# A change to a kernel

A Trainium2 kernel in raw Bass. Each change is traced through the code before it is run; then its result is given, and at the end why.

## The inputs

From the reference program:

~~~python
kernel_name = 'mk_prb_d1_jaxref_r4_f7dfc9'
_drawn_inputs = setup_inputs
def setup_inputs(seed: int=0):
    np.random.seed(seed)
    _w = jnp.asarray
    def _L0_attn_setup():
        import jax, jax.numpy as jnp
        import numpy as np
        B, S, D, H = (2, 512, 512, 16)
        HD = D // H
        def _alibi_slopes(num_heads):
            ratio = 2.0 ** (-8.0 / num_heads)
            return ratio ** jnp.arange(1, num_heads + 1, dtype=jnp.float32)
        key = jax.random.key(seed)
        ks = jax.random.split(key, 9)
        sd = 1.0 / np.sqrt(D)
        inp = {'x': jax.random.normal(ks[0], (B, S, D), dtype=jnp.float32)}
        for i, name in enumerate(['Wq', 'Wk', 'Wv', 'Wo']):
            inp[name] = jax.random.normal(ks[1 + i], (D, D), dtype=jnp.float32) * sd
        for i, name in enumerate(['bq', 'bk', 'bv', 'bo']):
            inp[name] = jax.random.normal(ks[5 + i], (D,), dtype=jnp.float32) * 0.02
        return inp
    _L0_attn_in = _L0_attn_setup()
    def _L0_ffn_setup():
        import jax, jax.numpy as jnp
        import numpy as np
        E = 8
        TOP_K = 2
        D = 512
        F_E = 2048 // E
        EPS = 1e-06
        SCALE = E / TOP_K
        key = jax.random.key(seed)
        ks = jax.random.split(key, 6)
        B, S = (2, 512)
        std = 0.02
        return {'hidden_states': jax.random.normal(ks[0], (B, S, D), jnp.float32), 'router_w': jax.random.normal(ks[1], (E, D), jnp.float32) * std, 'norm_w': jnp.ones((D,), jnp.float32), 'gate_w': jax.random.normal(ks[2], (E, D, F_E), jnp.float32) * std, 'up_w': jax.random.normal(ks[3], (E, D, F_E), jnp.float32) * std, 'down_w': jax.random.normal(ks[4], (E, F_E, D), jnp.float32) * std}
    _L0_ffn_in = _L0_ffn_setup()
    _d = {'L0_attn_x': _L0_attn_in['x'], 'L0_attn_Wq': _L0_attn_in['Wq'], 'L0_attn_bq': _L0_attn_in['bq'], 'L0_attn_Wk': _L0_attn_in['Wk'], 'L0_attn_bk': _L0_attn_in['bk'], 'L0_attn_Wv': _L0_attn_in['Wv'], 'L0_attn_bv': _L0_attn_in['bv'], 'L0_attn_Wo': _L0_attn_in['Wo'], 'L0_attn_bo': _L0_attn_in['bo'], 'L0_ffn_router_w': _L0_ffn_in['router_w'], 'L0_ffn_norm_w': _L0_ffn_in['norm_w'], 'L0_ffn_gate_w': _L0_ffn_in['gate_w'], 'L0_ffn_up_w': _L0_ffn_in['up_w'], 'L0_ffn_down_w': _L0_ffn_in['down_w']}
    _x0 = _d['L0_attn_x']
    _d['L0_attn_x'] = jax.random.normal(jax.random.fold_in(jax.random.key(seed), 1), (2, 2048, 512), dtype=_x0.dtype)
    del _x0
    return _d
def setup_inputs(seed=0):
    import zlib
    import numpy as np
    out = dict(_drawn_inputs(seed))
    spreads = {'L0_ffn_norm_w': (1.0, 0.2)}
    factors = {'L0_attn_bq': 8.0, 'L0_attn_bk': 8.0, 'L0_attn_bv': 3.213, 'L0_attn_bo': 3.144}
    for name, (base, spread) in spreads.items():
        noise = np.random.default_rng([zlib.crc32(name.encode()), seed]).standard_normal(out[name].shape)
        drawn = base * np.exp(spread * noise) if base else spread * noise
        out[name] = jnp.asarray(drawn.astype(out[name].dtype))
    for name, factor in factors.items():
        out[name] = (out[name] * factor).astype(out[name].dtype)
    return out
~~~

## The kernel

This version passes the check below. Parts that the changes do not touch are left out, as marked.

~~~python
import collections
import itertools
from contextlib import ExitStack
import concourse.bass as bass
from concourse import mybir
F32 = mybir.dt.float32
F32R = mybir.dt.float32r
BF16 = mybir.dt.bfloat16
I32 = mybir.dt.int32
U32 = mybir.dt.uint32
ACT = mybir.ActivationFunctionType
ALU = mybir.AluOpType
AX = mybir.AxisListType
P = 128
B, S, D, H = 2, 2048, 512, 16
HD = D // H
E, TOP_K = 8, 2
F = 2048 // E
T = B * S
TT = T // P
QT = S // P
KD = D // P
KF = F // P
CH = 512
TPC = CH // P
NCH = T // CH
G = D // P
HPG = P // HD
NH = B * H
NMT = (TOP_K * T + E * (P - 1)) // P
# ... lines 31 to 35 left out
def score_units():
    def whole(qc, kt):
        return [(qc, kt, CH * qc, CH, 0)]
    def from_diagonal(qc, i, at):
        return (qc, TPC * qc + i, CH * qc + P * i, CH - P * i, at)
    units = []
    for a in range(0, S // CH, 2):
        b = a + 1
        units += [whole(a, kt) for kt in range(TPC * a + 1)] + [[from_diagonal(a, 3, 0), from_diagonal(a, 1, P)], whole(b, 0)]
        units += [[from_diagonal(a, 2, 0), from_diagonal(b, 2, CH // 2)]]
        units += [whole(b, kt) for kt in range(1, TPC * b + 1)] + [[from_diagonal(b, 3, 0), from_diagonal(b, 1, P)]]
    assert TPC == 4
    return units
S_UNITS = score_units()
NS = len(S_UNITS)
M_WIDE = 512
M_PARTS = S // M_WIDE
# ... lines 53 to 57 left out
def masked_count(h, u):
    diagonal = [bool(s_diagonals(v)) for v in range(NS)]
# ... lines 60 to 67 left out
    return k0 + w == (qt + 1) * P
LAST_UNIT = [max(u for u in range(NS) for part in S_UNITS[u] if part[0] == qc) for qc in range(S // CH)]
KIND = "PPWPPPPPPWPPPPQPPPWPPQPQPPWPPWQPPP"
ORDER = ("SMMMVVVMVMMVLSSMVMLLSMVMMVOVSLMSMVSLSMLMLVSMSMVSLMLMLVMMOVSMSSVMMSVMVMDOSLMVLLSVSMVSVMSMVSMMVSMVMSLD"
         "LVSLMLLVMDLSMVSMMSSVMSVLSVXWVSLVLLDSOVSVLLS")
# ... lines 73 to 78 stand in the diff
S_BANK = [u % S_BUFS for u in range(NS - 1)] + [1]
def attend_order():
    units = {"S": list(range(NS)), "M": list(range(NM)), "V": list(range(NS)), "X": [0], "W": [0],
             "L": [u for u in range(NS) if KIND[u] == "P"], "D": [u for u in range(NS) if KIND[u] == "Q"],
             "O": list(range(S // CH))}
    order, seen = [], collections.Counter()
    for kind in ORDER:
        at = seen[kind] - BACK.get(kind, 0)
        order.append((kind, units[kind][at], int(at < 0)))
        seen[kind] += 1
# ... lines 89 to 99 stand in the diff
def units_between(u):
    return next(d for d in range(1, NS + 1) if P_SLOT[(u - d) % NS] == P_SLOT[u])
PV_START = max(units_between(u) for u in range(NS))
VS = 3 * HD
UW = 2 * P
NU = T // UW
IW = H * S // P
# ... lines 107 to 126 left out
class Links:
    def __init__(self, eng, sem):
        self.eng, self.sem, self.base, self.n = eng, sem, 0, 0
    def __call__(self, ins):
        self.issue(ins)
        self.settle()
    def issue(self, ins):
        self.n += 1
        ins.then_inc(self.sem, 1)
    def settle(self):
        self.eng.wait_ge(self.sem, self.base + self.n)
def attention_and_experts(nc, x, Wq, bq, Wk, bk, Wv, bv, Wo, bo, rwT, nw, gate_w, up_w, down_w,
                          cst, rows, alibi, spread, token_pairs, no_pairs, no_rows, out):
    with ExitStack() as top:
        def dram(name, shape, dt):
            return nc.dram_tensor(name, shape, dt).ap()
        q_hi_d, q_lo_d = dram("q_hi_d", [B, D, S], F32), dram("q_lo_d", [B, D, S], F32)
        k_hi_d, k_lo_d = dram("k_hi_d", [B, D, S], F32), dram("k_lo_d", [B, D, S], F32)
        ctx_d = dram("ctx_d", [B * D, S], F32)
        weight_sums_d = dram("weight_sums_d", [NH, S], F32)
        inverse_d = dram("inverse_d", [2, NH, S], F32)
        bias_d = dram("bias_d", [2, H, S], F32)
        xn_d = dram("xn_d", [T + P, D], F32)
        list_d = dram("list_d", [NMT * P, 2], I32)
        v_d = dram("v_d", [B, H, P, QT * VS], F32)
        def sb(ctx, name, shape, dt):
            return ctx.enter_context(nc.sbuf_tensor(name, shape, dt))
        def ps(ctx, name, shape, dt=F32):
            return ctx.enter_context(nc.psum_tensor(name, shape, dt))
        def sem(ctx, name):
            return ctx.enter_context(nc.semaphore(name))
# ... lines 158 to 165 left out
        with ExitStack() as held:
            gu_at = nc.sbuf_base
            gu_raw = sb(held, "gu_raw", [P, E, KD, 2 * F], F32)
            w_lo = nc.alloc_sbuf_tensor_at("gu_lo", [P, E, KD, 2 * F], F32R, offset=gu_at)
            pairs = sb(held, "pairs", [P, TT, TOP_K, 2], I32)
            k_at = nc.sbuf_base
            k_last = sb(held, "k_last", [P, S], F32R)
            q_at = nc.sbuf_base
            q_last = sb(held, "q_last", [P, S], F32R)
            v_at = nc.sbuf_base
            v_last = sb(held, "v_last", [P, QT, VS], F32R)
            inv_at = nc.sbuf_base
            inv_st = sb(held, "inv_st", [2 * NH, S], F32R)
            tile_rows = sb(held, "tile_rows", [P, ROWS_RING], I32)
            stored = [sem(held, f"stored{r}") for r in range(X_RING)]
            rows_ready = sem(held, "rows_ready")
            xg_loaded = [sem(held, f"xg_loaded{p}") for p in range(2)]
            w_down_loaded = sem(held, "w_down_loaded")
            def at(name, offset, shape, dt):
                return nc.alloc_sbuf_tensor_at(name, shape, dt, offset=offset)[tuple(slice(None) for _ in shape)]
            wo_raw, wo_lo = (at(name, k_at, [P, G, D], dt) for name, dt in (("wo_raw", F32), ("wo_lo", F32R)))
            wo_hi = at("wo_hi", q_at, [P, G, D], F32R)
            spread_raw = at("spread_raw", q_at, [2 * NH, D], F32)
            inv = at("inv", v_at, [P, IW], F32)
            inv_hi, inv_lo = (at(name, v_at + 4 * IW * a, [P, IW], F32R) for a, name in ((1, "inv_hi"), (2, "inv_lo")))
            spread_r = at("spread_r", v_at + 4 * IW * 3, [2 * NH, D], F32R)
            xg = [at(f"xg{p}", v_at + 4 * (IW + D * p), [P, D], F32) for p in range(2)]
            with ExitStack() as early:
                k_st, q_st, k_slot, q_slot = [], [], [], []
                for r in range(HEADS_RING - 1):
                    k_slot.append(nc.sbuf_base)
                    k_st.append(sb(early, f"k_st{r}", [P, S], F32R))
                    q_slot.append(nc.sbuf_base)
                    q_st.append(sb(early, f"q_st{r}", [P, S], F32R))
                values_at = nc.sbuf_base
                v_split = [sb(early, f"v_split{r}", [P, QT, VS], F32R) for r in range(HEADS_RING - 1)]
# ... lines 202 to 207 left out
                st_loaded = [sem(early, f"st_loaded{r}") for r in range(HEADS_RING)]
                v_loaded = [sem(early, f"v_loaded{r}") for r in range(HEADS_RING)]
# ... lines 210 to 221 left out
def project(nc, sb, ps, sem, t):
# ... lines 223 to 239 left out
    with ExitStack() as ctx:
# ... lines 241 to 323 left out
        def _(sp):
# ... lines 325 to 344 left out
            sp.dma_start(al_raw[:, :], t["alibi"].rearrange("h (a n) -> (h a) n", n=CH)).then_inc(al_loaded, 16)
# ... lines 346 to 353 left out
            def load_slot(n, r):
                for p in range(QK_RING):
                    sp.wait_ge(qk_stored[p], 32 + 32 * 2 * G // QK_RING * (NCH // B))
# ... lines 357 to 361 left out
            def chunk(c, par, load, last=False, slot=()):
# ... lines 363 to 380 left out
                if last:
                    for p in range(2):
                        sp.wait_ge(v_stored[p], 16 + 16 * NCH // B // 2)
# ... lines 384 to 399 left out
        def _(pool):
            def w_low(w):
                pool.wait_ge(w_hi_done, w + 1)
                nc.gpsimd.tensor_tensor(w_lo[:, w], w_from[w][:, :, :], w_hi[w][:, :, :].bitcast(F32),
                                        ALU.subtract).then_inc(w_split, 1)
# ... lines 405 to 412 left out
            nc.gpsimd.tensor_tensor(al[:, 1], al_raw[:, :], al[:, 0].bitcast(F32), ALU.subtract).then_inc(al_ready, 1)
# ... lines 414 to 426 left out
            def v_low(c, par, j):
                pool.wait_ge(v_high_ready, TPC * c + j + 1)
                nc.gpsimd.tensor_tensor(v_rows[:, par, :, j, 2 * HD:VS], v_raw[:, j].rearrange("p (h w) -> p h w", h=H),
                                        v_rows[:, par, :, j, 0:HD].bitcast(F32), ALU.subtract).then_inc(v_low_ready, 1)
# ... lines 431 to 445 left out
        def _(act):
            def w_high(w):
                act.wait_ge(w_raw_loaded[w], 16)
                nc.scalar.activation(w_hi[w][:, :, :], w_from[w][:, :, :], ACT.Copy).then_inc(w_hi_done, 1)
# ... lines 450 to 461 left out
            def x_high(c, par, k, first=False):
                act.wait_ge(xt_ready, KD * c + k + 1)
                nc.scalar.activation(x_hi[par][:, k], turned_x(k, first), ACT.Copy).then_inc(xh_ready, 1)
# ... lines 465 to 469 left out
            def v_high(c, par, j):
# ... lines 471 to 473 left out
                nc.scalar.activation(v_rows[:, par, :, j, 0:HD], v_raw[:, j].rearrange("p (h w) -> p h w", h=H),
                                     ACT.Copy).then_inc(v_high_ready, 1)
# ... lines 476 to 509 left out
        def _(dve):
# ... lines 511 to 530 left out
            def normalise(c, par):
                dve.wait_ge(sd_ready, c + 1)
                inverse_root(rstd[:, :], ve[:, :], sd[:, :])
                for j in range(TPC):
                    nc.vector.tensor_scalar(xs[par][:, j], xs[par][:, j], mv[:, j, 0:1], rstd[:, j:j + 1],
                                            ALU.subtract, ALU.mult).then_inc(xn_ready, 1)
# ... lines 537 to 542 left out
            def x_low(c, par, k, first=False):
                dve.wait_ge(xh_ready, KD * c + k + 1)
                nc.vector.tensor_tensor(x_lo[par][:, k], turned_x(k, first), x_hi[par][:, k].bitcast(F32),
                                        ALU.subtract).then_inc(xl_ready, 1)
            def qk_low(c, g):
                dve.wait_ge(qk_hi_ready, 2 * G * c + g + 1)
                nc.vector.scalar_tensor_tensor(qk_lo[:, g % QK_RING], pj[:, g % BANKS], b_col[:, g // G, g % G:g % G + 1],
                                               qk_hi[:, g % QK_RING].bitcast(F32), ALU.add,
                                               ALU.subtract).then_inc(pj_used, 1)
# ... lines 552 to 594 left out
            nc.vector.tensor_tensor(rw[:, :, E:2 * E], rw_raw[:, :, :], rw[:, :, 0:E].bitcast(F32),
                                    ALU.subtract).then_inc(rw_ready, 1)
            router_scale(0, 0)
            def take_maximum(m):
# ... lines 599 to 601 left out
                scores, top = first_bank(m)[:, 0:w], m_part[:, part, qt:qt + 1]
# ... lines 603 to 606 left out
                else:
                    nc.vector.tensor_reduce(top, scores, AX.X, ALU.max).then_inc(m_taken, 1)
# ... lines 609 to 612 left out
            def maxima_rows():
                dve.wait_ge(m_scored, NM + 1)
                step(nc.vector.tensor_copy(m_rows[:, 0], mp[0:QT, 0:P]))
                nc.vector.tensor_tensor(m_rows[:, 1], mp[0:QT, 0:P], m_rows[:, 0].bitcast(F32),
                                        ALU.subtract).then_inc(m_rows_ready, 1)
# ... lines 618 to 662 left out
        def _(pe):
# ... lines 664 to 682 left out
            def tile(c, g, pairs, maxima=()):
# ... lines 684 to 688 left out
                for n in range(3):
                    for m in maxima[n:n + 1]:
# ... lines 691 to 698 left out
            def qk_tile(c, par, g, maxima):
                w, cols = g // G, slice((g % G) * P, (g % G + 1) * P)
                tile(c, g, lambda k: ((w_hi[w][:, k, cols], x_hi[par][:, k]), (w_hi[w][:, k, cols], x_lo[par][:, k]),
                                      (w_lo[:, w, k, cols], x_hi[par][:, k])), maxima)
            def v_tile(c, par, j, maxima):
                rows = slice(j * P, (j + 1) * P)
                tile(c, 2 * G + j, lambda k: ((x_hi[par][:, k, rows], w_hi[2][:, k]), (x_lo[par][:, k, rows], w_hi[2][:, k]),
                                                 (x_hi[par][:, k, rows], w_lo[:, 2, k])), maxima)
            def router_rows(c, par):
                pe.wait_ge(rw_ready, 1)
                pe.wait_ge(r_used, c + 1)
                for k in range(KD):
                    for n, part in enumerate((x_hi, x_lo)):
# ... lines 712 to 748 left out
def attend(nc, sb, ps, sem, t):
# ... lines 750 to 755 left out
    with ExitStack() as ctx:
        probs = sb(ctx, "probs", [P, P_RING, CH], F32)
        probs_hi = sb(ctx, "probs_hi", [P, P_RING, CH], F32R)
        probs_lo = sb(ctx, "probs_lo", [P, P_RING, CH], F32R)
        high_sums = sb(ctx, "high_sums", [2 * HD, 2, CH], F32)
# ... lines 761 to 775 left out
        opens = t["at"]("opens", t["k_slot"][0] + 10528, [1, NMT + 1], F32)
        past = t["at"]("past", t["k_slot"][0] + 10816, [1, NMT + 1], F32)
# ... lines 778 to 781 left out
        s_ps = ps(ctx, "s_ps", [P, S_BUFS, CH])
        o_ps = ps(ctx, "o_ps", [P, 2, CH])
# ... lines 784 to 787 left out
        lo_ready_pool = sem(ctx, "lo_ready_pool")
        lo_ready_dve = sem(ctx, "lo_ready_dve")
# ... lines 790 to 793 left out
        counted = sem(ctx, "counted")
        gap_ready = sem(ctx, "gap_ready")
        ratio_ready = sem(ctx, "ratio_ready")
        ids_loaded = sem(ctx, "ids_loaded")
# ... lines 798 to 803 stand in the diff
        inverted = sem(ctx, "inverted")
        inv_hi_ready = sem(ctx, "inv_hi_ready")
        inv_ready = sem(ctx, "inv_ready")
        inv_stored = sem(ctx, "inv_stored")
        inv_loaded = sem(ctx, "inv_loaded")
        dve_step = sem(ctx, "dve_step2")
        QCS = S // CH
        block = t["block"]
        def low_operands(u):
            return probs_lo[:, P_SLOT[u]], probs[:, P_SLOT[u]], probs_hi[:, P_SLOT[u]].bitcast(F32)
# ... lines 814 to 816 left out
        def _(sp):
# ... lines 818 to 827 left out
            def store_context(n, qc):
                sp.wait_ge(o_added, 2 + QCS * n + qc + 1)
                at = slice(qc * CH, (qc + 1) * CH)
                sp.dma_start(t["ctx_d"][bass.ds(n * HD, HD), at], high_sums[0:HD, qc % 2, :]).then_inc(ctx_stored[qc % 2], 16)
# ... lines 832 to 845 stand in the diff
                                sp.wait_ge(pv_done, PV_START + NS * n)
# ... lines 847 to 852 stand in the diff
                        place_maxima(n + 1, (r + 1) % HEADS_RING)
            def load_gate_up(n):
                assert NH == E * KD
                for part, name in enumerate(("gate_w", "up_w")):
# ... lines 857 to 860 left out
            def load_last_slot():
                sp.wait_ge(pv_done, PV_START + NS * (NH - 2))
                sp.dma_start(t["wo_raw"], t["Wo"].rearrange("(g p) n -> p g n", p=P)).then_inc(wo_loaded, 16)
                for b in range(B):
                    sp.dma_start(t["spread_raw"][2 * H * b:2 * H * (b + 1), :], t["spread"]).then_inc(spread_loaded, 16)
                for p in range(2):
                    sp.wait_ge(ctx_stored[p], 32 + 32 * H * QCS // 2)
                sp.dma_start(t["inv"], inverse_rows(t["weight_sums_d"][0:H, :])).then_inc(weight_sums_loaded, 16)
            def first_inverses():
                sp.wait_ge(inv_ready, 1)
                for part, src in enumerate((t["inv_hi"], t["inv_lo"])):
                    sp.dma_start(inverse_rows(t["inverse_d"][part, 0:H, :]), src.bitcast(F32)).then_inc(inv_stored, 16)
                sp.wait_ge(inv_stored, 32)
                for part in range(2):
                    sp.dma_start(t["inv_st"][part * H:(part + 1) * H, :].bitcast(F32),
                                 t["inverse_d"][part, 0:H, :]).then_inc(inv_loaded, 16)
            step_n(0, 0, before=False)
            for p in range(2):
                sp.wait_ge(t["v_stored"][p], 16 + 16 * NCH // 2 + 16 * p)
            for p in range(QK_RING):
                sp.wait_ge(t["qk_stored"][p], 32 + 32 * 2 * G // QK_RING * NCH)
            sp.dma_start(pairs[:, :, :, :].rearrange("p a k c -> p (a k c)"), t["token_pairs"]).then_inc(ids_loaded, 16)
# ... lines 883 to 894 stand in the diff
                sp.wait_ge(ctx_stored[p], 32 + 32 * NH * QCS // 2)
            for r in range(HEADS_RING):
                sp.wait_ge(st_loaded[r], 16 * ST_DMAS * len(range(r, NH, HEADS_RING)))
                sp.wait_ge(v_loaded[r], 16 * len(range(r, NH, HEADS_RING)))
            sp.wait_ge(m_placed, 32 * NH)
            sp.wait_ge(ids_loaded, 16)
        @block.gpsimd
        def _(pool):
            def low_part(n, u):
# ... lines 904 to 920 stand in the diff
                act.sem_inc(ctx_stored[p], 32)
            act.sem_inc(o_added, 2)
            def weights(n, u):
                if s_diagonals(u):
                    act.wait_ge(s_masked, masked_count(n, u))
                else:
# ... lines 927 to 935 stand in the diff
                act.wait_ge(ctx_stored[qc % 2], 32 * (QCS // 2 * n + qc // 2 + 1))
                nc.scalar.activation(high_sums[:, qc % 2, :], o_ps[0:2 * HD, qc % 2, :], ACT.Copy).then_inc(o_copied, 1)
# ... lines 938 to 956 stand in the diff
            V = nc.vector
            def take_maximum(n, m):
                qt, part = M_UNITS[m]
                w = m_span(m)[1]
                dve.wait_ge(m_scored, M_SLOTS * n + m + 1)
                scores, top = m_ps[:, m % M_BUFS, 0:w], m_part[:, part, qt:qt + 1]
                if m_diagonal(m):
                    dve.sem_inc(max_held, 1)
                    V.tensor_tensor_reduce(scores, scores, mask_row[:, M_WIDE - w:], 1.0, NEG, ALU.add, ALU.max,
                                           top).then_inc(m_taken, 1)
                else:
                    V.tensor_reduce(top, scores, AX.X, ALU.max).then_inc(m_taken, 1)
# ... lines 969 to 971 left out
            def low_part(n, u):
                dve.wait_ge(p_ready, NS * n + u + 1)
                V.tensor_tensor(probs_lo[:, P_SLOT[u]], s_ps[:, S_BANK[u]], probs_hi[:, P_SLOT[u]].bitcast(F32),
                                ALU.subtract).then_inc(lo_ready_dve, 1)
            def mask_scores(n, u):
# ... lines 977 to 979 left out
                dve.wait_ge(s_ready, NS * n + u + 1)
# ... lines 981 to 986 left out
            def maxima_rows(n):
# ... lines 988 to 991 left out
                V.tensor_tensor(m_rows[:, 1], src, m_rows[:, 0].bitcast(F32), ALU.subtract).then_inc(m_rows_ready, 1)
            def add_sums(n, qc):
                dve.wait_ge(o_copied, QCS * n + qc + 1)
                high = high_sums[0:HD, qc % 2, :]
                V.tensor_tensor(high, o_ps[2 * HD:VS, qc % 2, :], high, ALU.add).then_inc(o_added, 1)
            numbers, firsts = t["rows_c"][:, 0:E], t["rows_c"][0:1, E:]
            shift = P.bit_length() - 1
            def place_tokens():
                top_val = t["top_val"]
                share = pairs[:, :, :, 1].bitcast(F32)
                V.tensor_tensor(gap[:, :], top_val[:, :, 1], top_val[:, :, 0], ALU.subtract).then_inc(gap_ready, 1)
                step.issue(V.tensor_copy(idx_f[:, :, :], t["top_idx"][:, :, 0:TOP_K]))
# ... lines 1004 to 1008 left out
                step.issue(last)
# ... lines 1010 to 1016 left out
                step.issue(V.tensor_scalar(denom[:, :], ratio[:, :], 1.0, None, ALU.add))
                yield
                step.settle()
                step.issue(V.reciprocal(denom[:, :], denom[:, :]))
                yield
                step.settle()
                step.issue(V.tensor_scalar(share[:, :, 0], denom[:, :], MOE_SCALE, None, ALU.mult))
                yield
                step.settle()
                step.issue(V.tensor_tensor(share[:, :, 1], share[:, :, 0], ratio[:, :], ALU.mult))
# ... lines 1027 to 1029 left out
                step.issue(V.tensor_copy(counts[:, :, :, :], m_ps[:, 0, :].rearrange("p (a t e) -> p a t e", a=2, t=TT)))
# ... lines 1031 to 1035 left out
                step.issue(last)
                yield
                step.settle()
                step.issue(V.tensor_scalar(padded_i[:, :], so_far[:, TT - 1, :], float(P - 1), None, ALU.add))
                yield
                step.settle()
                step.issue(V.tensor_scalar(padded_i[:, :], padded_i[:, :], shift, shift, ALU.logical_shift_right,
# ... lines 1043 to 1045 left out
                step.issue(V.tensor_copy(padded[:, :], padded_i[:, :]))
                yield
                step.settle()
                step.issue(V.tensor_tensor_scan(ends[:, :], t["ones"][:, 0:E], padded[:, :], 0.0, ALU.mult, ALU.add))
                yield
                step.settle()
                step.issue(V.tensor_tensor(starts[:, :], ends[:, :], padded[:, :], ALU.subtract))
                yield
                step.settle()
                step.issue(V.tensor_tensor(base[:, :, :], so_far[:, :, :], counts[:, 1], ALU.subtract))
                yield
                step.settle()
                step.issue(V.tensor_tensor(base[:, :, :], base[:, :, :], counts[:, 0], ALU.add))
                yield
                step.settle()
                step.issue(V.tensor_tensor(base[:, :, :], base[:, :, :], starts[:, :].unsqueeze(1).to_broadcast([P, TT, E]), ALU.add))
# ... lines 1062 to 1065 left out
                step.issue(last)
# ... lines 1067 to 1070 left out
                step.issue(last)
                yield
                step.settle()
                step.issue(V.tensor_copy(slot_tile_i[:, :, :], slot_f[:, :, :]))
                yield
                step.settle()
                step.issue(V.tensor_scalar(slot_tile_i[:, :, :], slot_tile_i[:, :, :], shift, None, ALU.logical_shift_right))
                yield
                step.settle()
                step.issue(V.tensor_copy(slot_tile[:, :, :], slot_tile_i[:, :, :]))
                yield
                step.settle()
                step.issue(V.tensor_scalar(slot_f[:, :, :], slot_f[:, :, :], float(NMT), None, ALU.mult))
                yield
                step.settle()
                step.issue(V.tensor_scalar(slot_tile[:, :, :], slot_tile[:, :, :], float(P * NMT - 1), None, ALU.mult))
                yield
                step.settle()
                V.tensor_tensor(t["slot"][:, :, :], slot_f[:, :, :], slot_tile[:, :, :], ALU.subtract)
                step.issue(V.tensor_tensor(passed[:, :, :], firsts.unsqueeze(2).to_broadcast([1, NMT + 1, E]),
# ... lines 1091 to 1093 left out
                step.issue(V.tensor_reduce(te_f[:, :], passed[:, :, :], AX.X, ALU.add))
                yield
                step.settle()
                V.tensor_scalar(t["tile_expert"][:, :], te_f[:, :], float(E - 1), None, ALU.min)
                after = t["add_after"]
                V.memset(opens[:, 0:1], 1.0)
                V.tensor_tensor(opens[:, 1:], te_f[:, 1:], te_f[:, 0:NMT], ALU.not_equal)
                V.tensor_scalar(past[:, :], te_f[:, :], float(E), None, ALU.is_ge)
# ... lines 1102 to 1108 stand in the diff
                yield
                step.settle()
                step.issue(V.tensor_copy(past[:, :], after[:, :]))
                yield
                step.settle()
                step.issue(V.tensor_scalar(opens[:, :], opens[:, :], 16.0, None, ALU.mult))
                yield
                step.settle()
                step.issue(V.tensor_tensor(opens[:, :], opens[:, :], past[:, :], ALU.add))
# ... lines 1118 to 1134 stand in the diff
                        take_maximum(n + 1, u)
                    if maxima and kind == "X":
# ... lines 1137 to 1144 stand in the diff
            with nc.vector.Fori(1, NH - 1) as n:
# ... lines 1146 to 1171 stand in the diff
                qt, part = M_UNITS[m]
                k0, w = m_span(m)
                if m >= M_BUFS:
                    pe.wait_ge(m_taken, M_SLOTS * n + m - M_BUFS + 1)
                elif not first:
                    pe.wait_ge(m_rows_ready, n)
                nc.tensor.matmul(m_ps[:, m % M_BUFS, 0:w], q_st[r][0:ROW_MAX, qt * P:(qt + 1) * P],
                                 k_st[r][0:ROW_MAX, k0:k0 + w], start=True, stop=True).then_inc(m_scored, 1)
            def transpose_maxima(n):
                pe.wait_ge(m_taken, M_SLOTS * (n + 1))
                nc.tensor.transpose(m_ps[0:QT, NM % M_BUFS, 0:P], m_max[:, :], ident).then_inc(m_scored, 1)
# ... lines 1183 to 1189 stand in the diff
                for qc, kt, q0, w, at in S_UNITS[u]:
                    last = nc.tensor.matmul(s_ps[:, S_BANK[u], at:at + w], k_st[r][0:ROWS, kt * P:(kt + 1) * P],
# ... lines 1192 to 1207 stand in the diff
                        nc.tensor.matmul(dst, values, probs_hi[here], start=(kt == 0), stop=True, skip_group_check=True)
                        last = nc.tensor.matmul(dst, values, probs_lo[here], start=False, stop=True, skip_group_check=True)
                last.then_inc(pv_done, 1)
            pe.sem_inc(pv_done, PV_START)
            pe.wait_ge(*used[0])
            pe.wait_ge(*used[1])
            pe.wait_ge(q_ones, HEADS_RING)
            def count_tokens():
                pe.wait_ge(m_rows_ready, NH)
# ... lines 1217 to 1219 left out
                nc.tensor.matmul(m_ps[:, 0, TT * E:2 * TT * E], t["ones"], hot2, start=True, stop=True).then_inc(counted, 1)
            def step_n(n, r, v_round, st_round=None, before=True):
                maxima = st_round is not None
                r1 = (r + 1) % HEADS_RING
# ... lines 1224 to 1231 stand in the diff
                    if kind == "V" and not back:
                        if u == 0:
                            pe.wait_ge(v_loaded[r], 16 * v_round)
                        value_products(n, r, u)
                    if kind == "V" and back and before:
                        value_products(n - 1, (r - 1) % HEADS_RING, u)
                    if maxima and kind == "M":
                        maximum_tile(n + 1, r1, u)
                    if maxima and kind == "W":
                        transpose_maxima(n + 1)
            step_n(0, 0, 1, st_round=1, before=False)
            with nc.tensor.Fori(0, LOOPS) as i:
                for k in range(1, HEADS_RING + 1):
# ... lines 1245 to 1253 stand in the diff
    BATCH_UNITS = NU // B
    assert NU == 2 * E
    w_raw, w_hi, w_lo, w_down, pairs = t["gu_raw"], t["w_hi"], t["w_lo"], t["w_down"], t["pairs"]
    wo_hi, wo_lo, spread, inv_st = t["wo_hi"], t["wo_lo"], t["spread_r"], t["inv_st"]
    inv, inv_hi, inv_lo = t["inv"], t["inv_hi"], t["inv_lo"]
    xg, xg_loaded, tile_rows, rows_ready = t["xg"], t["xg_loaded"], t["tile_rows"], t["rows_ready"]
    stored, w_down_loaded = t["stored"], t["w_down_loaded"]
    with ExitStack() as ctx:
        sums = sb(ctx, "sums", [P, 2, G, UW], F32)
# ... lines 1263 to 1271 left out
        weight_sums_loaded = sem(ctx, "o_weight_sums_loaded")
        inverted = sem(ctx, "o_inverted")
        inv_hi_ready = sem(ctx, "o_inv_hi_ready")
        inv_ready = sem(ctx, "o_inv_ready")
# ... lines 1276 to 1291 left out
        def _(sp):
            def inverse_rows(d):
                return d.rearrange("n (a b) -> (n a) b", b=IW)
            def load_sums(u):
                b, at = u // BATCH_UNITS, u % BATCH_UNITS * UW
                sp.dma_start(sums[:, u % 2], t["ctx_d"][b * D:(b + 1) * D, at:at + UW].rearrange("(g p) n -> p g n", p=P)
# ... lines 1298 to 1305 left out
            sp.dma_start(inv, inverse_rows(t["weight_sums_d"][H:NH, :])).then_inc(weight_sums_loaded, 16)
# ... lines 1307 to 1311 left out
            def store_inverses():
                sp.wait_ge(inv_ready, 1)
                for part, src in enumerate((inv_hi, inv_lo)):
                    sp.dma_start(inverse_rows(t["inverse_d"][part, H:NH, :]), src.bitcast(F32)).then_inc(inv_stored, 16)
            def load_inverses():
                sp.wait_ge(inv_stored, 32)
                for part in range(2):
                    at = 2 * H + part * H
                    sp.dma_start(inv_st[at:at + H, :].bitcast(F32), t["inverse_d"][part, H:NH, :]).then_inc(inv_loaded, 16)
# ... lines 1321 to 1342 left out
        def _(pool):
# ... lines 1344 to 1364 left out
        def _(act):
# ... lines 1366 to 1368 left out
            for u in range(NU):
                act.wait_ge(ctx_ready, u + 1)
                act.wait_ge(projected, u + 1)
                nc.scalar.activation(ctx_hi[:, u % 2], sums[:, u % 2], ACT.Copy).then_inc(hi_ready, 1)
                nc.scalar.activation(half(w_hi, u), half(w_raw, u), ACT.Copy).then_inc(w_hi_ready, 1)
        @block.vector
        def _(dve):
# ... lines 1376 to 1382 left out
            def context_low(u):
                dve.wait_ge(hi_ready, u + 1)
                V.tensor_tensor(ctx_lo[:, u % 2], sums[:, u % 2], ctx_hi[:, u % 2].bitcast(F32), ALU.subtract).then_inc(lo_ready, 1)
# ... lines 1386 to 1398 left out
            dve.wait_ge(weight_sums_loaded, 16)
            V.reciprocal(inv, inv).then_inc(inverted, 1)
            context_low(0)
            dve.wait_ge(inverted, 1)
            V.tensor_copy(inv_hi, inv).then_inc(inv_hi_ready, 1)
            dve.wait_ge(inv_hi_ready, 1)
            V.tensor_tensor(inv_lo, inv, inv_hi.bitcast(F32), ALU.subtract).then_inc(inv_ready, 1)
# ... lines 1406 to 1415 left out
        def _(pe):
# ... lines 1417 to 1441 left out
def experts(nc, sb, ps, sem, t):
# ... lines 1443 to 1446 left out
    R = ROWS_RING
    with ExitStack() as ctx:
# ... lines 1449 to 1463 left out
        held = sem(ctx, "held")
# ... lines 1465 to 1487 left out
        def over_tiles(engine, step, at=0):
# ... lines 1489 to 1495 left out
        def _(sp):
# ... lines 1497 to 1502 left out
        def _(pool):
            def hold():
                pool.sem_inc(held, 1)
# ... lines 1506 to 1554 left out
        def _(act):
            def high(n, p):
                act.wait_ge(x_turned, 2 + n + 1)
                act.wait_ge(h_ready, n + 1)
                nc.scalar.activation(x_hi[:, p], xt_ps[:, p], ACT.Copy).then_inc(x_hi_ready, 1)
# ... lines 1560 to 1563 left out
            def inner_high(n, p):
                act.wait_ge(inner_turned, 2 + n + 1)
                act.wait_ge(y_made, n + 1)
                nc.scalar.activation(inner_hi[:, p], turned(p), ACT.Copy).then_inc(inner_hi_ready, 1)
            def down_high(n, p):
                e = expert_of(act, n)
                act.wait_ge(y_made, n + 1)
                nc.scalar.activation(wd_hi[p][:, :, :], down_of(e), ACT.Copy).then_inc(wd_hi_ready, 1)
            def scale(n, p, first):
# ... lines 1573 to 1576 left out
                nc.scalar.activation(y[:, p], y_ps[:, p], ACT.Copy, scale=share[:, p:p + 1]).then_inc(y_scaled, 1)
# ... lines 1578 to 1597 left out
        def _(dve):
            V = nc.vector
            def low(n, p):
                dve.wait_ge(x_hi_ready, n + 1)
                V.tensor_tensor(x_lo[:, p], xt_ps[:, p], x_hi[:, p].bitcast(F32), ALU.subtract).then_inc(x_lo_ready, 1)
# ... lines 1603 to 1609 left out
            def inner_low(n, p):
                dve.wait_ge(inner_hi_ready, n + 1)
                V.tensor_tensor(inner_lo[:, p], turned(p), inner_hi[:, p].bitcast(F32), ALU.subtract).then_inc(inner_lo_ready, 1)
# ... lines 1613 to 1631 left out
        def _(pe):
# ... lines 1633 to 1712 left out
~~~

## The check

Each version is built for the chip and then run in the instruction-level simulator with its race detector on. The run must end, and the outputs must be finite and agree with the reference within bounds. A version can fail by a data race, a semaphore race, a deadlock, NaN or inf, wrong values, a read of memory that it has not written, or a refusal by the build. The simulator fills memory that was never written with NaN and refuses most reads of bytes that still belong to an earlier tile. The race detector takes semaphore waits and drains, with what follows from them, as order. Queue order serves between TensorE's matmuls and transposes, except in the row-tile case below; on another engine it does not order a compute instruction's write after an earlier compute instruction's read, whatever the distance. It also counts as data races, when nothing orders them, two engines on one PSUM bank and 32-partition quadrant, reads included; two matmuls from different row tiles of one tiling mode into one bank and quadrant; and two Pool instructions in which different Q7 cores both read or both write the same 16 partitions, the cores being counted from each operand's start partition. A wait on an engine's compute instruction covers its earlier compute instructions. Most reads of SBUF or PSUM bytes last written under another tensor's name are refused, padding included.

## Change 1, to the kernel above

~~~diff
--- before.py
+++ after.py
@@ -73,6 +73,7 @@
 BACK = {'V': 8, 'L': 4, 'O': 1}
 HEADS_RING = 3
 P_RING = 9
+LAST_WHOLE = (1, 3, 5, 8, 11, 14, 16, 18, 20, 23, 26, 29, 31, 32, 33)
 P_SLOT = [*range(8), *range(9), *range(8), *range(9)]
 assert len(P_SLOT) == NS
 M_BUFS, S_BUFS = 3, 3
@@ -89,11 +90,43 @@
     assert all(seen[kind] == len(units[kind]) for kind in units)
     return order
 ATTEND = attend_order()
-FREE_TURNS = [i for i, (kind, u, back) in enumerate(ATTEND) if kind == "M" and "O" in [a[0] for a in ATTEND[:i]]]
+LAST_KIND = "".join("PW"[u in LAST_WHOLE] for u in range(NS))
+LAST_LAG = 6
+def last_order():
+    waiting = {k: [(k, u, 1) for u in range(n)] for k, n in (("V", 0), ("L", 0), ("O", 0))}
+    for kind, u, back in ATTEND:
+        if back:
+            waiting[kind].append((kind, u, 1))
+    waiting["V"] += [("V", u, 0) for u in range(NS)]
+    waiting["L"] += [("L", u, 0) for u in range(NS) if LAST_KIND[u] == "P"]
+    waiting["O"] += [("O", u, 0) for u in range(S // CH)]
+    due = [2] + [u + LAST_LAG + 3 for u in LAST_UNIT]
+    order, late = [], BACK["V"]
+    for u in range(NS + LAST_LAG + 4):
+        if u < NS:
+            order.append(("S", u, 0))
+        while waiting["L"] and (waiting["L"][0][2] or waiting["L"][0][1] < u):
+            order.append(waiting["L"].pop(0))
+        if u >= NS:
+            order += waiting["L"]
+            waiting["L"] = []
+        for _ in range(2):
+            if waiting["V"] and (waiting["V"][0][2] or waiting["V"][0][1] <= u - LAST_LAG):
+                order.append(waiting["V"].pop(0))
+        if waiting["O"] and due[0] <= u:
+            order.append(waiting["O"].pop(0))
+            due.pop(0)
+    assert not any(waiting.values())
+    return order
+LAST_ATTEND = last_order()
 LOOPS = (NH - 2) // HEADS_RING
 assert LOOPS * HEADS_RING == NH - 2
+def is_last(n):
+    return isinstance(n, int) and n == NH - 1
+def kinds(n):
+    return LAST_KIND if is_last(n) else KIND
 def low_count(h, u):
-    return KIND.count(KIND[u]) * h + KIND[:u + 1].count(KIND[u])
+    return KIND.count(kinds(h)[u]) * h + kinds(h)[:u + 1].count(kinds(h)[u])
 def bank_before(u):
     at = max((v for v in range(u) if S_BANK[v] == S_BANK[u]), default=None)
     return (at, 0) if at is not None else (max(v for v in range(NS) if S_BANK[v] == S_BANK[u]), 1)
@@ -798,6 +831,7 @@
         gu_loaded = sem(ctx, "gu_loaded")
         wo_loaded = sem(ctx, "wo_loaded")
         wo_hi_ready = sem(ctx, "wo_hi_ready")
+        wo_lo_ready = sem(ctx, "wo_lo_ready")
         spread_loaded = sem(ctx, "spread_loaded")
         spread_ready = sem(ctx, "spread_ready")
         weight_sums_loaded = sem(ctx, "weight_sums_loaded")
@@ -832,14 +866,11 @@
                 sp.dma_start(t["weight_sums_d"][bass.ds(n, 1), at], high_sums[HD:HD + 1, qc % 2, :]).then_inc(ctx_stored[qc % 2], 16)
             sp.wait_ge(k_ones, HEADS_RING)
             sp.wait_ge(q_ones, HEADS_RING)
-            def step_n(n, r, load_ahead=True, maxima=True, before=True, after_sums=0, then=None):
-                sums = 0
-                for kind, u, back in ATTEND:
+            def step_n(n, r, load_ahead=True, before=True, then=None):
+                maxima = not is_last(n)
+                for kind, u, back in ATTEND if maxima else LAST_ATTEND:
                     if kind == "O" and (before or not back):
                         store_context(n - back, u)
-                        sums += 1
-                        if sums == after_sums:
-                            then()
                     if kind == "O" and u == 1:
                         if load_ahead:
                             if before:
@@ -847,6 +878,8 @@
                             else:
                                 load_values(n + 1, r + 1)
                             load(n + 2, (r + 2) % HEADS_RING)
+                        if then:
+                            then()
                         if before:
                             load_gate_up(n)
                     if maxima and kind == "W":
@@ -883,12 +916,11 @@
             with nc.sync.Fori(0, E) as i:
                 for k in range(1, HEADS_RING + 1):
                     step_n(HEADS_RING * i + k, k % HEADS_RING)
-            for n in range(HEADS_RING * E + 1, NH - 1):
-                step_n(n, n % HEADS_RING, load_ahead=n < NH - 2)
-            load_last_slot()
+            for n in range(HEADS_RING * E + 1, NH - 2):
+                step_n(n, n % HEADS_RING)
+            step_n(NH - 2, (NH - 2) % HEADS_RING, load_ahead=False, then=load_last_slot)
             load_gate_up(0)
-            step_n(NH - 1, (NH - 1) % HEADS_RING, load_ahead=False, maxima=False, after_sums=2, then=first_inverses)
-            store_context(NH - 1, QCS - 1)
+            step_n(NH - 1, (NH - 1) % HEADS_RING, load_ahead=False, then=first_inverses)
             sp.wait_ge(gu_loaded, 32 * NH)
             sp.wait_ge(inv_loaded, 32)
             for p in range(2):
@@ -904,17 +936,19 @@
                 pool.wait_ge(p_ready, NS * n + u + 1)
                 nc.gpsimd.tensor_tensor(*low_operands(u), ALU.subtract).then_inc(lo_ready_pool, 1)
             def step_n(n, before=True):
-                for kind, u, back in ATTEND:
+                for kind, u, back in LAST_ATTEND if is_last(n) else ATTEND:
                     if kind == "L" and (before or not back):
                         low_part(n - back, u)
+                    if is_last(n) and (kind, u) == ("S", 20):
+                        split_wo()
+            def split_wo():
+                pool.wait_ge(wo_hi_ready, G)
+                nc.gpsimd.tensor_tensor(t["wo_lo"], t["wo_raw"], t["wo_hi"].bitcast(F32), ALU.subtract).then_inc(wo_lo_ready, 1)
             step_n(0, before=False)
             with nc.gpsimd.Fori(0, LOOPS) as i:
                 for k in range(1, HEADS_RING + 1):
                     step_n(HEADS_RING * i + k)
             step_n(NH - 1)
-            for kind, u, back in ATTEND:
-                if back and kind == "L":
-                    low_part(NH - 1, u)
         @block.scalar
         def _(act):
             for p in range(2):
@@ -927,9 +961,10 @@
                     act.wait_ge(s_ready, NS * n + u + 1)
                 act.wait_ge(pv_done, PV_START + NS * n + u - units_between(u) + 1)
                 scores = s_ps[:, S_BANK[u]]
-                if KIND[u] != "W":
+                kind = kinds(n)[u]
+                if kind != "W":
                     nc.scalar.activation(probs_hi[:, P_SLOT[u]], scores, ACT.Exp, scale=SCALE)
-                nc.scalar.activation(scores if KIND[u] == "Q" else probs[:, P_SLOT[u]], scores, ACT.Exp,
+                nc.scalar.activation(scores if kind == "Q" else probs[:, P_SLOT[u]], scores, ACT.Exp,
                                      scale=SCALE).then_inc(p_ready, 1)
             def take_sums(n, qc):
                 act.wait_ge(pv_done, PV_START + NS * n + LAST_UNIT[qc] + 1)
@@ -938,19 +973,24 @@
             def share_weights():
                 act.wait_ge(gap_ready, 1)
                 nc.scalar.activation(ratio[:, :], gap[:, :], ACT.Exp).then_inc(ratio_ready, 1)
-            def step_n(n, before=True, share_at=None):
-                for i, (kind, u, back) in enumerate(ATTEND):
-                    if i == share_at:
-                        share_weights()
+            def high_wo(g):
+                act.wait_ge(spread_ready, 1)
+                act.wait_ge(wo_loaded, 16)
+                nc.scalar.activation(t["wo_hi"][:, g], t["wo_raw"][:, g], ACT.Copy).then_inc(wo_hi_ready, 1)
+            def step_n(n, before=True):
+                for kind, u, back in LAST_ATTEND if is_last(n) else ATTEND:
                     if kind == "S":
                         weights(n, u)
                     if kind == "O" and (before or not back):
                         take_sums(n - back, u)
+                    if is_last(n) and kind == "S" and u == 6:
+                        share_weights()
+                    if is_last(n) and kind == "S" and 10 <= u < 10 + 2 * G and u % 2:
+                        high_wo((u - 10) // 2)
             step_n(0, before=False)
             with nc.scalar.Fori(1, NH - 1) as n:
                 step_n(n)
-            step_n(NH - 1, share_at=FREE_TURNS[2])
-            take_sums(NH - 1, QCS - 1)
+            step_n(NH - 1)
         @block.vector
         def _(dve):
             step = Links(dve, dve_step)
@@ -1102,7 +1142,7 @@
                 step.issue(V.tensor_scalar(after[:, :], firsts, float(P), 0.0, ALU.subtract, ALU.max))
                 yield
                 step.settle()
-                step.issue(V.tensor_tensor(opens[:, :], opens[:, :], past[:, :], ALU.max))
+                step.issue(V.tensor_tensor(opens[:, :], opens[:, :], past[:, :], ALU.is_gt))
                 yield
                 step.settle()
                 step.issue(V.tensor_scalar(after[:, :], after[:, :], 8, 4, ALU.logical_shift_right, ALU.logical_shift_left))
@@ -1118,17 +1158,26 @@
                 yield
                 step.settle()
                 V.tensor_copy(after[:, :], opens[:, :])
-            def step_n(n, maxima=True, before=True, then=(), pieces=None):
-                for i, (kind, u, back) in enumerate(ATTEND):
+            def first_inverses():
+                dve.wait_ge(weight_sums_loaded, 16)
+                V.reciprocal(t["inv"], t["inv"]).then_inc(inverted, 1)
+                dve.wait_ge(inverted, 1)
+                V.tensor_copy(t["inv_hi"], t["inv"]).then_inc(inv_hi_ready, 1)
+                dve.wait_ge(inv_hi_ready, 1)
+                V.tensor_tensor(t["inv_lo"], t["inv"], t["inv_hi"].bitcast(F32), ALU.subtract).then_inc(inv_ready, 1)
+            def spread_matrix():
+                dve.wait_ge(spread_loaded, 16 * B)
+                V.tensor_copy(t["spread_r"], t["spread_raw"]).then_inc(spread_ready, 1)
+            def step_n(n, before=True):
+                maxima = not is_last(n)
+                pieces = None if maxima else place_tokens()
+                for kind, u, back in ATTEND if maxima else LAST_ATTEND:
                     if back and not before:
                         continue
                     if kind == "S":
                         mask_scores(n, u)
                     if kind == "O":
                         add_sums(n - back, u)
-                        for more in then[:1]:
-                            more()
-                        then = then[1:]
                     if kind == "D":
                         low_part(n - back, u)
                     if maxima and kind == "M":
@@ -1137,8 +1186,16 @@
                         fold_maxima(n + 1)
                     if maxima and kind == "W":
                         maxima_rows(n + 1)
-                    if pieces and i in FREE_TURNS:
-                        next(pieces, None)
+                    if pieces and kind == "S":
+                        for _ in range((u >= 3) + (u >= 13)):
+                            next(pieces, None)
+                        if u == 4:
+                            first_inverses()
+                        if u == 5:
+                            spread_matrix()
+                if pieces:
+                    for _ in pieces:
+                        pass
             step_n(0, before=False)
             start = step.n
             per = 1
@@ -1146,26 +1203,7 @@
                 step.base, step.n = start + (n - 1) * per, 0
                 step_n(n)
                 assert step.n == per, step.n
-            def first_inverses():
-                dve.wait_ge(weight_sums_loaded, 16)
-                V.reciprocal(t["inv"], t["inv"]).then_inc(inverted, 1)
-                dve.wait_ge(inverted, 1)
-                V.tensor_copy(t["inv_hi"], t["inv"]).then_inc(inv_hi_ready, 1)
-                dve.wait_ge(inv_hi_ready, 1)
-                V.tensor_tensor(t["inv_lo"], t["inv"], t["inv_hi"].bitcast(F32), ALU.subtract).then_inc(inv_ready, 1)
-            def split_wo():
-                dve.wait_ge(spread_loaded, 16 * B)
-                V.tensor_copy(t["spread_r"], t["spread_raw"]).then_inc(spread_ready, 1)
-                dve.wait_ge(wo_loaded, 16)
-                dve.wait_ge(spread_ready, 1)
-                V.tensor_copy(t["wo_hi"], t["wo_raw"]).then_inc(wo_hi_ready, 1)
-                dve.wait_ge(wo_hi_ready, 1)
-                V.tensor_tensor(t["wo_lo"], t["wo_raw"], t["wo_hi"].bitcast(F32), ALU.subtract)
-            pieces = place_tokens()
-            step_n(NH - 1, maxima=False, then=(first_inverses, split_wo), pieces=pieces)
-            for _ in pieces:
-                pass
-            add_sums(NH - 1, QCS - 1)
+            step_n(NH - 1)
         @block.tensor
         def _(pe):
             def maximum_tile(n, r, m, first=False):
@@ -1183,7 +1221,7 @@
             def score_tile(n, r, u, first=False):
                 held, back = bank_before(u)
                 if not (first and back):
-                    if KIND[held] == "Q":
+                    if kinds(n - back)[held] == "Q":
                         pe.wait_ge(lo_ready_dve, low_count(n - back, held))
                     else:
                         pe.wait_ge(p_ready, NS * (n - back) + held + 1)
@@ -1192,16 +1230,17 @@
                                             q_st[r][0:ROWS, q0:q0 + w], start=True, stop=True)
                 last.then_inc(s_ready, 1)
             def value_products(n, r, u):
-                if KIND[u] == "W":
+                whole = kinds(n)[u] == "W"
+                if whole:
                     pe.wait_ge(p_ready, NS * n + u + 1)
                 else:
-                    pe.wait_ge(lo_ready_dve if KIND[u] == "Q" else lo_ready_pool, low_count(n, u))
+                    pe.wait_ge(lo_ready_dve if kinds(n)[u] == "Q" else lo_ready_pool, low_count(n, u))
                 for qc, kt, q0, w, at in S_UNITS[u]:
                     if kt == 0:
                         pe.wait_ge(o_added, QCS * n + qc + 1)
                     dst, values = o_ps[0:VS, qc % 2, q0 - qc * CH:CH], v_split[r][:, kt, :]
                     here = (slice(None), P_SLOT[u], slice(at, at + w))
-                    if KIND[u] == "W":
+                    if whole:
                         last = nc.tensor.matmul(dst, values.bitcast(F32), probs[here],
                                                 start=(kt == 0), stop=True, skip_group_check=True)
                     else:
@@ -1224,8 +1263,8 @@
                 pe.wait_ge(m_placed, 32 * (n + 1))
                 if maxima:
                     pe.wait_ge(st_loaded[r1], 16 * ST_DMAS * st_round)
-                for i, (kind, u, back) in enumerate(ATTEND):
-                    if not maxima and i == FREE_TURNS[5]:
+                for kind, u, back in ATTEND if maxima else LAST_ATTEND:
+                    if not maxima and (kind, u) == ("S", 9):
                         count_tokens()
                     if kind == "S":
                         score_tile(n, r, u, first=not before)
@@ -1245,9 +1284,6 @@
                     step_n(HEADS_RING * i + k, k % HEADS_RING, i + k // HEADS_RING + 1,
                            st_round=i + (k + 1) // HEADS_RING + 1)
             step_n(NH - 1, (NH - 1) % HEADS_RING, (NH - 1) // HEADS_RING + 1)
-            for kind, u, back in ATTEND:
-                if back and kind == "V":
-                    value_products(NH - 1, (NH - 1) % HEADS_RING, u)
 def output(nc, sb, ps, sem, t):
     TPU = UW // P
     KH = KD // 2
~~~

### Trace

1. Hunks in order:
 - `LAST_WHOLE`, `LAST_KIND`, `last_order()`, `is_last`, `kinds`: a separate plan for head 31, with no "Q" units. `low_count` follows `kinds(h)`.
 - New semaphore `wo_lo_ready`.
 - SP: `load_last_slot` moves into step 30 and `first_inverses` to "O", u == 1 of step 31. Tail stores move into the step.
 - Pool: `LAST_ATTEND`, and `split_wo` at ("S", 20). The tail of lows is removed.
 - ACT: `kinds(n)`, `high_wo` in four slices, `share_weights` after S 6.
 - DVE: `ALU.max` becomes `ALU.is_gt` on `opens`. `first_inverses` and `spread_matrix` move to S 4 and S 5. Pieces start at S 3.
 - PE: `kinds`, `count_tokens` before S 9, tail products removed.

2. `S_UNITS` by hand: 9 units for qc 0 and 1, then 25 for qc 2 and 3, so NS = 34 and `LAST_UNIT` = 3, 8, 20, 33. In `last_order`, `due` = [2, 12, 17, 29, 42]. V holds back units 26..33, then 0..33. Trips u = 0..3 pop two back V each (26,27 to 32,33). Trips 4 and 5 pop none, u = 6 pops V0, u = 39 pops V33. The loop ends at u = 43, so O 3 at 42 fits. Every P unit is flushed from L by u = 34. The assert holds.

3. Are counts continuous into head 31? `is_last` needs an int, so the loops over heads 1..30 use `KIND`, and `n - back` = 30 does too. `low_count(31, u)` for a "P" unit is `KIND.count("P") * 31` plus the P units of `LAST_KIND` so far. The pool issues its back L units of head 30 before those of 31, so the total matches. For u < 3, `kinds(n - back)[held]` reads head 30's kind, where "Q" still waits on `lo_ready_dve`. The counts close.

4. Does "O" back at u = 2, ahead of V32 and V33, stall? ACT in `take_sums(30, 3)` waits for V33 of head 30 before weights of unit 3. PE needs S3, whose bank 0 was held by unit 0, and `p_ready` of unit 0 is already given. V32 and V33 need only head 30's lows, which the pool gives early. PE arrives, and ACT resumes.

5. A middle trip, u = 15: PE issues S15, then V9 (qc 2, kt 0), which waits for `o_added` of qc 0. O 0 stands at u = 12 on ACT and DVE, after V3 at u = 9. Unit 8 reuses slot 0 with distance 8 and needs V0, issued at u = 6. V19 at u = 25 needs O 1, at u = 17. V33 at u = 39 precedes O 3 at 42. No cycle appears.

6. May DVE scratch overwrite slot 0 keys or queries still being read? `opens` lies in slot 0, at `k_slot[0]` + 10528, which is past the 8192 bytes of keys and so in `q_st[0]`, and head 30 uses r = 0. Pieces first run at S 3, after `add_sums(30, 3)` at u = 2. That waits `o_copied`, which ACT issues after V33 of head 30, behind every score of head 30. The Trainium skill's TensorE page says matmuls start and complete in program order. Head 31 uses slot 1. The early start is ordered.

7. Pieces against other engines. `gap_ready` comes in the first piece, at u = 3. ACT exponentiates it after weights of unit 6. If DVE blocks on `ratio_ready`, units 4, 5 and 6 have no diagonal and need no mask, so ACT gets there. For `counted`, PE counts before S 9, and S 8 needs `p_ready` only of unit 5. `m_rows_ready` reached NH through `maxima_rows(31)` in step 30. The exact waits before the token matmuls are left out, but they concern earlier pieces.

8. Moved loads: `load_last_slot` waits `PV_START + NS * 30`, so all products through head 29 are done; 29 % 3 = 2 is the slot at `k_at`, `q_at`, `v_at`. Heads 30 and 31 use slots 0 and 1. `ctx_stored` is awaited to 32 + 32*16*2 = 1056, covering heads 0..15. `inv` is therefore safe to write. `gu_loaded`: heads 1..31 plus `load_gate_up(0)` give 32 groups, matching `32 * NH`.

9. Wo split. `spread_raw` and `wo_hi` share `q_at`; `high_wo` waits `spread_ready`, which follows DVE's read. ACT slices at u = 11, 13, 15, 17 give g = 0..3. The pool waits `wo_hi_ready` at G = 4, then writes `wo_lo` over `wo_raw` in place, after ACT's reads. All operands are SBUF, legal for the pool. `wo_lo_ready` has no printed waiter. The former DVE write had no increment at all, and `output` allocates new SBUF over attend's, so the phase boundary must order it; that line is left out.

10. Inverses: DVE at S 4 waits `weight_sums_loaded`, issued in SP's step 30. SP's `first_inverses` runs at O 1 of step 31, after DVE gave `inv_ready`. No circular wait exists. SP's final stores now come from O 3 in the plan, so `ctx_stored` reaches its total.

11. `opens` with `is_gt`: 1 only where the expert changes and the tile is not past the last expert. Past tiles formerly got 1, hence 16 more in `after`. For tile t, `after` is 16*((t-1)//2), plus 16 if it opens: tile 3 waits 32 when opening, else 16. This looks like the wait of the accumulating add on the preceding tile's add. Is that wait needed for past tiles? They hold only filler. `xn_d` has T + P rows, which suggests filler indices at or above T, beyond the T tokens of the output, so their adds would touch no real row. The filler values and the scatter are left out. If filler adds did reach memory, consecutive past tiles would race, as the Trainium skill's DMA page warns for accumulating DMAs on the same bytes.

12. Weighing: the attention rework closes on every printed wait. The riskiest new access is the scratch in slot 0 from S 3, closed by `add_sums(30, 3)` through `o_copied`. The lesser wait on past tiles leaves a possible data race, resting on unprinted lines, with the row count of `xn_d` arguing against it. The forecast is a pass.

Verdict before the run: it passes the check (chance of passing: 77 in 100).

### Result

The version failed with a data race.

~~~text
RaceCondition: Single-core race (core 0)
READ(out) without proper synchronization with prior op WRITE(out) that updates added1 to 544, but this READ only waited on added1 >= 528. Both are SDMA packets (numbered per (queue, engine) ring, over the whole run, in the order their producers registered them): prior is packet #205 on SWDGE queue 0 (qPoolDynamic) engine 4; current is packet #206 on SWDGE queue 0 (qPoolDynamic) engine 4: same ring (engine 4), but no packet from #205 up to (not including) #206 carries DMB, and a bit on the later packet itself orders nothing before it. Remedy: DMB on the earlier packet (or one between them) if t [cut]
Prior Instruction I-8421 :  PL DMACopy out=[dt.float32@out_set:[[512, 4224], [1, 512]]] in=[dt.float32@y_7794_set+512:[[1024, 128], [1, 512]], dt.int32@tile_rows_set+3:[[8, 128], [1, 1]], R[Pool_last_index_8419]] queue=qPoolDynamic mode=Copy oob_is_err=True cce_op=AluOpType.add single_packet=False ant_dge_precooked=False  update:S[added1]+=16
Current Instruction I-8437 :  PL DMACopy out=[dt.float32@out_set:[[512, 4224], [1, 512]]] in=[dt.float32@y_7794_set:[[1024, 128], [1, 512]], dt.int32@tile_rows_set+4:[[8, 128], [1, 1]], R[Pool_last_index_8435]] queue=qPoolDynamic mode=Copy oob_is_err=True cce_op=AluOpType.add single_packet=False ant_dge_precooked=False  update:S[added0]+=16
~~~

## Trying a fix

Step 11 found this race and discounted it. The later add, tile 68, waited only for `added1` 528 = 16 * ((68 - 1) // 2), while tile 67's add raises it to 544. `out` has 4224 = T + P rows, so filler adds reach memory. `ALU.max` restores the missing 16.

~~~diff
--- before.py
+++ after.py
@@ -1143,5 +1143,5 @@
                 yield
                 step.settle()
-                step.issue(V.tensor_tensor(opens[:, :], opens[:, :], past[:, :], ALU.is_gt))
+                step.issue(V.tensor_tensor(opens[:, :], opens[:, :], past[:, :], ALU.max))
                 yield
                 step.settle()
~~~

With `ALU.max`, every tile whose `past` is 1 gets the 16 again, so tile 68 waits for `added1` 544 before its add. The line is the one of the passing kernel, and tile 67's increment does not depend on tile 68, so no deadlock follows. The attention rework has run without complaint up to these late adds. What remains is a later fault that the race hid, in the last tiles or in the values, which seems unlikely. Chance of passing: 95 in 100.

The patched version passed the check.

The run confirms that the 16 dropped by `ALU.is_gt` set off the race; the patched version was not run on a chip. The patch cures the fault and gives up only the lesser wait on past tiles; the attention rework stays. "so filler adds reach memory" leans on left-out lines: 4224 rows in `out` show room for filler rows, and the filler indices are not printed, so it is likely and not shown.

## Why change 1 failed

Two adds that accumulate into the same rows of `out` are safe only when the later one is issued after the earlier one has completed; a wait on the earlier one's completion semaphore gives that. The rule is on the DMA page of the Trainium skill; one ring does not order a read after an earlier write. Before the change, `ALU.max` gave every past tile that wait, opened or not; `ALU.is_gt` leaves `opens` at 0 for every past tile, so it loses the 16.

On a chip additions could be lost, but likely only in spare rows; whether those rows count is not printed (not run).

The trace in hindsight. Step 11 reached the right line, formula and hazard, then step 12 set them aside. The quoted words "beyond the T tokens of the output, so their adds would touch no real row" may hold; the false step is to conclude from them that past tiles need no wait. Touching no token row does not mean touching no memory: spare rows of `out`, which the filler likely names, are still bytes in `out`.

The printed code pointed the other way. In the passing form `past` enters only `ALU.max`, before its buffer is reused, so its whole purpose was to force a wait on past tiles, opened or not. `xn_d` with T + P rows, cited as reassurance, hinted that filler indices name spare rows, which consecutive past tiles would share; that `out` has such rows too is shown only by the message. The DMA page was cited in the same step and should have decided the case.

The remaining counts recheck: NS = 34, `LAST_UNIT`, the 1056 of `ctx_stored`, and the 32 gate groups. Step 9's unwaited `wo_lo_ready` is no fault in any result: the patched version has it too, and it passed.

To carry over. When a change drops a wait for padding or filler tiles of an accumulating scatter, check whether those tiles name the same spare rows; two adds to the same unused rows must still be ordered, as the dropped wait on the earlier add's semaphore did.
